# A change to a kernel

A Trainium2 kernel in Tile for eight cores. Each change is traced through the code before it is run; then its result is given, and at the end why.

## The inputs

From the reference program:

~~~python
kernel_name = 'mk_hybrid_d1_jaxref_r8_64bb93'
~~~

The reference program's inputs, by name, type and shape, before any split over the cores:

~~~text
L0_attn_a_x: bfloat16 [8, 512, 128]
L0_attn_a_Wq: bfloat16 [128, 128]
L0_attn_a_Wk: bfloat16 [128, 128]
L0_attn_a_Wv: bfloat16 [128, 128]
L0_attn_a_Wb: bfloat16 [16, 128]
L0_attn_a_Wo: bfloat16 [128, 128]
L0_attn_a_conv_q: bfloat16 [128, 4]
L0_attn_a_conv_k: bfloat16 [128, 4]
L0_attn_a_conv_v: bfloat16 [128, 4]
L0_attn_a_o_norm_w: bfloat16 [8]
L0_attn_b_Wq: bfloat16 [128, 128]
L0_attn_b_Wk: bfloat16 [128, 128]
L0_attn_b_Wv: bfloat16 [128, 128]
L0_attn_b_Wo: bfloat16 [128, 128]
L0_attn_b_bo: bfloat16 [128]
L0_ffn_Wg: bfloat16 [128, 8]
L0_ffn_W1: bfloat16 [8, 128, 256]
L0_ffn_W2: bfloat16 [8, 256, 128]
~~~

## The kernel

This version passes the check below.

~~~python
import heapq
import numpy as np
import ml_dtypes
from concourse import mybir
BF = mybir.dt.bfloat16
F32 = mybir.dt.float32
ACT = mybir.ActivationFunctionType
ALU = mybir.AluOpType
def input_shard_spec():
    return {"L0_attn_a_x": (("core_a", "core_b", "hbm"), None, None)}
def _const_tables():
    p = np.arange(128)
    i32 = np.arange(32)
    first = {"ident": np.eye(128)}
    cols = {}
    e16 = np.zeros((128, 128))
    e16[:16] = (np.arange(16)[:, None] == p[None, :] // 8)
    first["e16"] = e16
    cols["blk"] = (p[:, None] // 8 == p[None, :] // 8) * 1.0
    h4 = ((p // 8) % 4)[:, None] == np.arange(4)[None, :]
    cols["mask512"] = np.repeat(h4 * 1.0, 128, axis=1)
    cols["strict_b"] = -1.0 * (i32[None, :] > (p[:, None] % 32))
    low = 1.0 * (i32[None, :] >= (p[:, None] % 32))
    cols["low_x"] = np.concatenate([low * (p[:, None] // 32 == g) for g in range(4)], axis=1)
    cols["nmaskx"] = -cols["blk"]
    cols["maskh"] = ((p // 8) % 4)[:, None] == (np.arange(32) // 8)[None, :]
    cols["blkm"] = cols["blk"] / 8.0
    cols["mask8"] = (p[:, None] // 8 == np.arange(16)[None, :]) * 1.0
    cols["caus"] = 1.0 * (p[None, :] >= p[:, None])
    out = []
    for t in (first, cols):
        off, n = {}, 0
        for k, v in t.items():
            off[k] = (n, v.shape[1])
            n += v.shape[1]
        out.append((np.concatenate(list(t.values()), axis=1).astype(ml_dtypes.bfloat16), off))
    return out
LAZY = []
class Buf:
    def __init__(self, shape, dt, name, space="S", tile=None, avail=0.0, long=False, tag=None, bufs=1, shared=False):
        self.shape, self.dt, self.name, self.space, self.tile, self.avail, self.long = shape, dt, name, space, tile, avail, long
        self.rd, self.wr, self.last = [], [], None
        self.tag, self.bufs, self.shared = tag, bufs, shared
        if space == "S" and tile is None and tag is None:
            LAZY.append(self)
    def __getitem__(self, idx):
        return View(self, ())[idx]
class View:
    def __init__(self, buf, chain, box=None):
        self.buf, self.chain, self.box = buf, chain, box
    def _add(self, item, box=None):
        return View(self.buf, self.chain + (item,), box or self.box)
    def __getitem__(self, idx):
        box = None
        if self.box is None:
            t = idx if isinstance(idx, tuple) else (idx,)
            box = []
            for d, n in enumerate(self.buf.shape):
                if d < len(t):
                    i = t[d]
                    box.append((i, i + 1) if isinstance(i, int) else i.indices(n)[:2])
                else:
                    box.append((0, n))
        return self._add(("i", idx), box)
    def __getattr__(self, name):
        if name.startswith("_"):
            raise AttributeError(name)
        def call(*a, **k):
            return self._add(("c", name, a, k))
        return call
    def real(self):
        v = self.buf.tile
        for it in self.chain:
            v = v[it[1]] if it[0] == "i" else getattr(v, it[1])(*it[2], **it[3])
        return v
def _real(x):
    return x.real() if isinstance(x, View) else x
class Op:
    __slots__ = ("alts", "pre", "succ", "npre", "prio", "bias", "bufs", "slots", "end", "eng", "start", "pe_cost", "idx", "ready", "n", "end0", "tagged", "outn", "cols", "locks", "floor", "mode")
class Rec:
    def __init__(self, nc):
        self.nc, self.ops, self.group, self.bias = nc, [], None, 0.0
    def add(self, alts, outs, ins, slots=0, cost=0.0):
        if self.group is not None and self.group.alts:
            op = self.group
            old = op.alts[0]
            op.alts = [(old[0], old[1] + [alts[0][1]], old[2] + alts[0][2])]
            op.slots += slots
        else:
            op = self.group if self.group is not None else Op()
            op.alts = [(e, [f], c) for e, f, c in alts]
            op.tagged, op.locks = set(), set()
            op.pre, op.succ, op.bufs, op.slots, op.bias = {}, [], set(), slots, self.bias
            op.idx = len(self.ops)
            op.cols = op.floor = 0.0
            op.mode = None
            self.ops.append(op)
        for v, w in [(v, False) for v in ins] + [(v, True) for v in outs]:
            b = v.buf
            box = v.box
            if b.space == "P" and b.tile is None:
                op.bufs.add(b)
            if b.tag is not None:
                op.tagged.add(b)
            if b.shared:
                op.locks.add(b)
            pe = alts[0][0] == "PE"
            whole = b.space == "P" and not b.shared
            last = b.last
            if last is not None and last[1] is op and last[2] == w and last[0] == box:
                continue
            b.last = (box, op, w)
            for obox, o in b.wr:
                if o is not op and ((whole and pe != (o.alts[0][0] == "PE")) or all(s < e2 and s2 < e for (s, e), (s2, e2) in zip(box, obox))):
                    op.pre[o] = 0 if w and not op.pre.get(o, 0) else 1
            if w:
                for obox, o in b.rd:
                    if o is not op and ((whole and pe != (o.alts[0][0] == "PE")) or all(s < e2 and s2 < e for (s, e), (s2, e2) in zip(box, obox))):
                        op.pre.setdefault(o, 0)
                b.wr.append((box, op))
            else:
                if whole:
                    for obox, o in b.rd:
                        if o is not op:
                            op.pre.setdefault(o, 0)
                b.rd.append((box, op))
        return op
    def grp(self):
        rec = self
        class G:
            def __enter__(s):
                rec.group = Op()
                rec.group.alts = None
            def __exit__(s, *a):
                rec.group = None
        return G()
PE_NS = 0.65
SWITCH = 5.0
XPE = (1, 1, 1, 1)
QKX = ("DVE", "Pool")
BIAS = [[13500.0] * 6, [9000.0] * 6, [4500.0] * 6, [0.0] * 6]
TICK = 3413.3
WEIGH = {"DVE": 0.0, "ACT": 0.3}
def order(ops, nbanks, fetch=True):
    raw_lat = {
        ("PE", "PE"): 0.0, ("PE", "ACT"): 197.0, ("PE", "DVE"): 197.0, ("PE", "Pool"): 197.0, ("PE", "SP"): 197.0,
        ("ACT", "ACT"): 145.0, ("ACT", "DVE"): 152.0, ("ACT", "PE"): 188.0, ("ACT", "Pool"): 170.0, ("ACT", "SP"): 150.0,
        ("DVE", "DVE"): 127.0, ("DVE", "ACT"): 128.0, ("DVE", "PE"): 165.0, ("DVE", "Pool"): 157.0, ("DVE", "SP"): 150.0,
        ("Pool", "Pool"): 98.0, ("Pool", "DVE"): 75.0, ("Pool", "ACT"): 75.0, ("Pool", "PE"): 110.0, ("Pool", "SP"): 110.0,
    }
    def lat(a, b, raw):
        if a == b and not raw:
            return 0.0
        return raw_lat[a, b]
    for op in ops:
        op.succ = []
        op.npre = len(op.pre)
        op.ready = {}
        op.end = None
    for op in ops:
        for o in op.pre:
            o.succ.append(op)
    for op in reversed(ops):
        c = min(a[2] for a in op.alts)
        if op.slots:
            c = max(c, op.slots * 14.25)
        best = 0.0
        e = op.alts[0][0]
        for s in op.succ:
            best = max(best, s.n + lat(e, s.alts[0][0], s.pre[op]))
        op.n = best + c
    for op in ops:
        op.prio = op.n + op.bias
    engines = ["PE", "ACT", "DVE", "Pool", "SP"]
    free = {e: 0.0 for e in engines}
    ready = {e: [] for e in engines}
    bank_free = [0.0] * nbanks
    held = {}
    bank_of = {}
    left = {}
    for op in ops:
        for b in op.bufs:
            left[b] = left.get(b, 0) + 1
    seq = []
    slot_pos, block_start = 62, [-1e9, -3650.0]
    tick_cols = {}
    last_mode = 128
    def push(op):
        for a in op.alts:
            ready[a[0]].append(op)
    for op in ops:
        if op.npre == 0:
            push(op)
    cache = {}
    ndone = 0
    total = len(ops)
    while ndone < total:
        best = None
        nfree = sorted(bank_free)
        for e in engines:
            cand = None
            for op in ready[e]:
                key = (op.idx, e)
                t0 = cache.get(key)
                if t0 is None:
                    t0 = 0.0
                    for o, raw in op.pre.items():
                        t0 = max(t0, o.end + lat(o.eng, e, raw))
                    t0 = max(t0, op.end0)
                    cache[key] = t0
                t = max(t0, free[e])
                if op.slots and op.mode != last_mode:
                    t = max(t, free[e] + 108.5)
                for b in op.locks:
                    for e2, o in held.get(b, {}).items():
                        if e2 != e:
                            t = max(t, o.end + raw_lat[e2, e])
                need = [b for b in op.bufs if b not in bank_of]
                if need:
                    k = len(need) + (2 if any(b.long for b in need) else 0)
                    t = max(t, nfree[k - 1] + 150.0)
                if t > 1e11:
                    continue
                if cand is None:
                    cand = [(t, op)]
                else:
                    cand.append((t, op))
            if not cand:
                continue
            tm = min(c[0] for c in cand)
            lim = max(tm, free[e]) + 1.0
            if e == "PE":
                lim += 110.0
                t, op = max((c for c in cand if c[0] <= lim), key=lambda c: c[1].prio - SWITCH * (c[0] - tm))
            else:
                t, op = max((c for c in cand if c[0] <= lim), key=lambda c: c[1].prio)
            if best is None or t < best[0]:
                best = (t, op, e)
        if best is None:
            raise RuntimeError("no unit can start")
        t, op, e = best
        cost = [a for a in op.alts if a[0] == e][0][2]
        if len(op.alts) > 1:
            ch = []
            for a in op.alts:
                t2 = max(cache.get((op.idx, a[0]), t), free[a[0]], t)
                ch.append((t2 + a[2] * (1.0 + WEIGH.get(a[0], 0.0)), t2, a[0], a[2]))
            _, t, e, cost = min(ch, key=lambda c: c[0])
        for b in op.bufs:
            if b not in bank_of:
                i = min(range(nbanks), key=lambda i: bank_free[i])
                bank_of[b] = i
                bank_free[i] = 1e12
        if e == "PE" and op.slots:
            k = int((t + 8600.0) / TICK)
            warm = tick_cols.get(k - 1, 0.0) >= 3060.0
            hot = warm and tick_cols.get(k - 2, 0.0) >= 3060.0
            rate = 0.52 if hot else (0.435 if warm else 0.834)
            cost = max(op.floor, op.cols * rate)
        if e == "PE" and op.slots and fetch:
            s = op.slots
            per = cost / s
            cur = t
            while s > 0:
                room = 256 - slot_pos % 256
                k = min(s, room)
                cur += k * per
                s -= k
                slot_pos += k
                if slot_pos % 256 == 0:
                    cur = max(cur, block_start[-1] + 3650.0)
                    block_start.append(cur)
            end = cur
        else:
            end = t + cost
        op.start, op.end, op.eng = t, end, e
        if op.slots:
            last_mode = op.mode
        if e == "PE":
            k = int((end + 8600.0) / TICK)
            tick_cols[k] = tick_cols.get(k, 0.0) + op.cols
        for b in op.locks:
            held.setdefault(b, {})[e] = op
        free[e] = end
        for b in op.bufs:
            left[b] -= 1
            if left[b] == 0:
                bank_free[bank_of[b]] = end
        for a in op.alts:
            ready[a[0]].remove(op)
        seq.append((t, len(seq), op, e, [(b, bank_of[b]) for b in op.bufs]))
        ndone += 1
        for s_ in op.succ:
            s_.npre -= 1
            if s_.npre == 0:
                push(s_)
    seq.sort(key=lambda r: (r[0], r[1]))
    return seq, max(r[2].end for r in seq)
def kernel(tc, ins, outs):
    nc = tc.nc
    out = outs[0]
    P = "L0_attn_a_"
    (tab1, off1), (tab2, off2) = _const_tables()
    ctab1 = nc.inline_tensor(tab1, name="ctab1")
    ctab2 = nc.inline_tensor(tab2, name="ctab2")
    NB = 5
    R = Rec(nc)
    LAZY.clear()
    with (
        tc.sbuf_pool(name="cst", bufs=1) as cp,
        tc.psum_pool(name="ps", bufs=1) as ps1,
    ):
        nc.scalar.preload_act_table_set("silu_and_others")
        def load(shape, name, src, eng, avail, dt=BF, view=None):
            t = cp.tile(shape, dt, name=name)
            eng.dma_start(out=t[:] if view is None else view(t), in_=src)
            return Buf(shape, dt, name, tile=t, avail=avail)
        def load_x(t, avail):
            return load([128, 128], f"x_in{t}", ins[P + "x"][0, 128 * t:128 * t + 128, :], nc.sync, avail)
        x_in = [load_x(0, 2300), load_x(1, 3020), None, None]
        ct1 = load([128, tab1.shape[1]], "ct1", ctab1[:, :], nc.scalar, 2850)
        wn, cwb = {}, {}
        for i, (k, cv) in enumerate([("Wk", "conv_k"), ("Wq", "conv_q"), ("Wv", "conv_v")]):
            wn[k] = load([128, 128], "n_" + k, ins[P + k][:, :], nc.sync, 3200 + 700 * i)
            cwb[k] = load([128, 128, 4], "cwb_" + k, ins[P + cv][:, :].rearrange("o j -> (o j)").partition_broadcast(128), nc.scalar, 3700 + 700 * i,
                          view=lambda t: t[:].rearrange("p o j -> p (o j)"))
        wb = load([16, 128], "wb", ins[P + "Wb"][:, :], nc.sync, 5200)
        ct2 = load([128, tab2.shape[1]], "ct2", ctab2[:, :], nc.sync, 6700)
        for t in (2, 3):
            x_in[t] = load_x(t, 7000)
        def C(k):
            if k in off1:
                o, n = off1[k]
                return ct1[:, o:o + n]
            o, n = off2[k]
            return ct2[:, o:o + n]
        ident = C("ident")
        wlist = [("aWo", P + "Wo"), ("bWq", "L0_attn_b_Wq"), ("bWk", "L0_attn_b_Wk"), ("bWv", "L0_attn_b_Wv"), ("bWo", "L0_attn_b_Wo")]
        for k, src in wlist:
            wn[k] = load([128, 128], "n_" + k, ins[src][:, :], nc.sync, 8500)
        onw = load([128, 1], "onw", ins[P + "o_norm_w"][:].unsqueeze(0).to_broadcast([16, 8]).unsqueeze(2), nc.sync, 9300)
        wg = load([128, 8], "wg", ins["L0_ffn_Wg"][:, :], nc.sync, 9300)
        bo = load([128, 128], "bo", ins["L0_attn_b_bo"][:].partition_broadcast(128), nc.sync, 9300)
        w1 = load([128, 8, 128, 2], "w1", ins["L0_ffn_W1"].rearrange("e d f -> d e f"), nc.sync, 11500,
                  view=lambda t: t[:].rearrange("d e p c -> d e (p c)"))
        w2 = load([128, 8, 2, 128], "w2", ins["L0_ffn_W2"].rearrange("e (p c) d -> p e c d", c=2), nc.sync, 13000)
        eng_of = {"PE": nc.tensor, "ACT": nc.scalar, "DVE": nc.vector, "Pool": nc.gpsimd}
        def views(xs):
            return [x for x in xs if isinstance(x, View)]
        def emit_of(e, m, a, k):
            def go():
                getattr(eng_of[e], m)(*[_real(x) for x in a], **{n: _real(x) for n, x in k.items()})
            return go
        def rec(alts, n_out=1, extra_w=(), extra_r=(), slots=0, cols=0.0, cols_w=True, mode=None):
            e, m, a, k, c = alts[0]
            outs_ = views(a[:n_out]) + views([k.get("accum_out")]) + list(extra_w)
            ins_ = views(a[n_out:]) + views([v for n, v in k.items() if n != "accum_out"]) + list(extra_r)
            op = R.add([(e, emit_of(e, m, a, k), c) for e, m, a, k, c in alts], outs_, ins_, slots=slots)
            av = max([v.buf.avail for v in ins_] + [0.0])
            op.cols += cols
            op.mode = mode
            op.floor += (25.0 if cols_w else 6.25) if slots else 0.0
            op.outn = outs_[0].buf.name if outs_ else None
            avail_of[op.idx] = max(avail_of.get(op.idx, 0.0), av)
            return op
        avail_of = {}
        def sb(shape, dt, name, tag=None, bufs=1):
            cnt[0] += 1
            return Buf(shape, dt, f"{name}_{cnt[0]}", tag=tag, bufs=bufs)
        cnt = [0]
        def bank(dt=F32, long=False):
            cnt[0] += 1
            return Buf([128, 512], dt, f"bk{cnt[0]}", space="P", long=long)
        def dve(m, n, *a, rate=1.04, base=67.0, **k):
            return rec([("DVE", m, a, k, base + rate * n)])
        def multi(engines, m, n, *a, rate=1.04, **k):
            alts = []
            for e in engines:
                if e == "DVE":
                    alts.append((e, m, a, k, 67.0 + rate * n))
                else:
                    alts.append((e, m, a, k, 110.0 + (3.0 if m == "tensor_scalar" else 2.16) * n))
            return rec(alts)
        def act(m, n, *a, psum=True, **k):
            return rec([("ACT", m, a, k, (51.0 if psum else 93.0) + n * 0.84)])
        def pool(m, n, *a, rate=2.16, base=110.0, **k):
            return rec([("Pool", m, a, k, base + rate * n)])
        def mm(o, l, r, n, conc=1, mode=None, **k):
            return rec([("PE", "matmul", (o, l, r), k, max(27.0, n * PE_NS) if conc == 1 else max(7.0, n * PE_NS / conc))], slots=2, cols=n / conc, cols_w=conc == 1, mode=mode or (128 if conc == 1 else 32))
        def tr(o, i):
            return rec([("PE", "transpose", (o, i, ident), {}, 128 * PE_NS)], slots=2, cols=128.0, mode=128)
        def copy(n, o, i, psum=True, engines=("ACT",)):
            alts = []
            for e in engines:
                if e == "ACT":
                    alts.append(("ACT", "copy", (o, i), {}, (51.0 if psum else 93.0) + n * 0.84))
                elif e == "DVE":
                    alts.append(("DVE", "tensor_copy", (o, i), {}, 67.0 + n * (1.04 if psum else 0.3)))
                else:
                    alts.append(("Pool", "tensor_copy", (o, i), {}, 110.0 + n * 1.0))
            return rec(alts)
        eps5 = Buf([128, 1], F32, "eps5", tile=cp.tile([128, 1], F32, name="eps5"))
        nc.gpsimd.memset(eps5.tile[:], 1e-5)
        epsn = Buf([128, 1], F32, "epsn", tile=cp.tile([128, 1], F32, name="epsn"))
        nc.gpsimd.memset(epsn.tile[:], 1e-18)
        epso = Buf([128, 1], F32, "epso", tile=cp.tile([128, 1], F32, name="epso"))
        nc.gpsimd.memset(epso.tile[:], 8e-6)
        nhalf = Buf([128, 4], F32, "nhalf", tile=cp.tile([128, 4], F32, name="nhalf"))
        nc.gpsimd.memset(nhalf.tile[:], -0.5)
        def held(name):
            t_ = ps1.tile([128, 512], F32, name=name)
            nc.vector.memset(t_[:, 0:256], 0.0)
            return Buf([128, 512], F32, name, space="P", tile=t_, shared=True)
        accb = held("acc")
        s_ps, kv_ps = accb[:, 0:32], accb[:, 64:208]
        resb = [held(f"res{i}") for i in range(2)]
        res = [resb[t % 2][:, 128 * (t // 2):128 * (t // 2) + 128] for t in range(4)]
        xnT = Buf([128, 515], BF, "xnT", tile=cp.tile([128, 515], BF, name="xnT"))
        nc.gpsimd.memset(xnT.tile[:, 0:3], 0.0)
        vps = []
        for t in range(4):
            vps.append(Buf([128, 16, 9], BF, f"vp{t}", tile=cp.tile([128, 16, 9], BF, name=f"vp{t}")))
            nc.gpsimd.memset(vps[t].tile[:], 1.0)
        junk = Buf([128, 512], BF, "junk", tile=cp.tile([128, 512], BF, name="junk"))
        nc.gpsimd.memset(junk.tile[:].bitcast(F32), 0.0)
        def add_res(t, l, r, n=128):
            mm(res[t], l, r, n, start=False, stop=True, skip_group_check=True)
        table = Buf([1], F32, "acttable", tile=0)
        def bc(ap, shape):
            return ap.to_broadcast(shape)
        def c32(ap):
            return ap.rearrange("p (c i) -> p c i", i=32)
        u8 = lambda ap: ap.rearrange("p (u d) -> p u d", d=8)
        G = [slice(32 * g, 32 * g + 32) for g in range(4)]
        def tanh(o, i, n):
            rec([("ACT", "activation", (o, i, ACT.Tanh), dict(scale=0.5), 51 + n * 0.84)], extra_r=[table[0:1]])
        def table_set(name):
            rec([("ACT", "preload_act_table_set", (name,), {}, 1290.0)], extra_w=[table[0:1]])
        def lnexp(o, i, fn, n, psum=True, **k):
            rec([("ACT", "activation", (o, i, fn), k, (51 if psum else 93) + (90 if "bias" in k else 0) + n * 0.84)], extra_r=[table[0:1]])
        def stats(x, mv):
            st_ = sb([128, 6], F32, "st")
            dve("bn_stats", 128, st_[:], x)
            dve("bn_aggr", 6, mv, st_[:])
        def norm_T(x, mv, rs, dst, engines=("DVE",)):
            xn = sb([128, 128], BF, "xn")
            multi(engines, "tensor_scalar", 128, xn[:], x, mv[:, 0:1], rs, rate=1.95, op0=ALU.subtract, op1=ALU.mult)
            tp = bank(BF)
            tr(tp[:, 0:128], xn[:])
            copy(128, dst, tp[:, 0:128], engines=("ACT", "DVE"))
        def ln1(t):
            mv = sb([128, 2], F32, "mv1")
            stats(x_in[t][:], mv[:])
            ve = sb([128, 1], F32, "ve")
            dve("tensor_scalar", 1, ve[:], mv[:, 1:2], 1e-5, None, op0=ALU.add)
            rs = sb([128, 1], F32, "rs1")
            rec([("Pool", "tensor_tensor", (rs[:], ve[:], nhalf[:, 0:1]), dict(op=ALU.pow), 505.0)])
            norm_T(x_in[t][:], mv, rs[:], xnT[:, 3 + 128 * t:131 + 128 * t], ("DVE", "Pool"))
        wc = {}
        def conv_weights(k):
            pw = bank(BF)
            tr(pw[:, 0:128], wn[k][:])
            wc[k] = sb([128, 4, 128], BF, "c_" + k)
            dve("tensor_tensor", 512, wc[k][:], bc(pw[:, 0:128].unsqueeze(1), [128, 4, 128]), cwb[k][:].rearrange("p o j -> p j o"), op=ALU.mult)
        wbe = sb([128, 128], BF, "wbe")
        kq = [sb([128, 4, 2, 32], BF, "kq") for t in range(4)]
        kh = [sb([128, 128], BF, "kh") for t in range(4)]
        vb = [sb([128, 128], BF, "vb") for t in range(4)]
        kqm = [sb([128, 4, 4, 64], BF, "kqm") for t in range(4)]
        kt = [sb([128, 3, 128], BF, "kt") for t in range(4)]
        sil = [sb([128, 3, 128], BF, "sil") for t in range(4)]
        beta = [sb([128, 128], BF, "beta") for t in range(4)]
        def project(t):
            z = bank()
            for i, k in enumerate(("Wk", "Wq", "Wv")):
                with R.grp():
                    for j in range(4):
                        mm(z[:, 128 * i:128 * i + 128], wc[k][:, j, :], xnT[:, 128 * t + j:128 * t + j + 128], 128, start=(j == 0), stop=(j == 3), skip_group_check=True)
            mm(z[:, 384:512], wbe[:], xnT[:, 3 + 128 * t:131 + 128 * t], 128, start=True, stop=True, skip_group_check=True)
            rec([("ACT", "activation", (sil[t][:].rearrange("p a b -> p (a b)"), z[:, 0:384], ACT.Silu), {}, 372.0)], extra_r=[table[0:1]])
            th = sb([128, 128], BF, "th")
            tanh(th[:], z[:, 384:512], 128)
            dve("tensor_scalar", 128, beta[t][:], th[:], 0.5, 0.5, rate=0.26, op0=ALU.mult, op1=ALU.add)
        def norm_tile(t):
            sq = sb([128, 2, 128], BF, "sq")
            dve("tensor_tensor", 256, sq[:], sil[t][:, 0:2, :], sil[t][:, 0:2, :], rate=0.52, op=ALU.mult)
            ss = bank()
            mm(ss[:, 0:256], C("blk"), sq[:].rearrange("p a b -> p (a b)"), 256, start=True, stop=True)
            lg = sb([128, 256], F32, "lg")
            lnexp(lg[:], ss[:, 0:256], ACT.Ln, 256, bias=epsn[:])
            rn = sb([128, 2, 128], F32, "rn")
            lnexp(rn[:].rearrange("p a b -> p (a b)"), lg[:], ACT.Exp, 256, psum=False, scale=-0.5)
            dve("scalar_tensor_tensor", 128, kh[t][:], rn[:, 0, :], 1e6, sil[t][:, 0, :], op0=ALU.min, op1=ALU.mult)
            dve("scalar_tensor_tensor", 128, kq[t][:, :, 1, :], c32(rn[:, 1, :]), 1e6, c32(sil[t][:, 1, :]), op0=ALU.min, op1=ALU.mult)
            dve("tensor_tensor", 128, kq[t][:, :, 0, :], c32(kh[t][:]), c32(beta[t][:]), rate=0.52, op=ALU.mult)
            multi(("DVE", "Pool") if t > 1 else ("DVE",), "tensor_tensor", 1024, kqm[t][:], bc(kq[t][:].rearrange("p c k i -> p c (k i)").unsqueeze(2), [128, 4, 4, 64]),
                  bc(C("mask512").rearrange("p (h b) -> p h b", b=128)[:, :, 0:64].unsqueeze(1), [128, 4, 4, 64]), rate=0.52, op=ALU.mult)
            dve("tensor_tensor", 128, vb[t][:], sil[t][:, 2, :], beta[t][:], rate=0.52, op=ALU.mult)
            dve("transpose", 128, kt[t][:, 0, :], kq[t][:, :, 0, :])
            dve("transpose", 128, kt[t][:, 1, :], vb[t][:])
            dve("transpose", 128, kt[t][:, 2, :], kh[t][:])
        class D:
            pass
        def warm():
            wb_ = bank()
            for i in range(3):
                mm(wb_[:], junk[:, 0:128], junk[:], 512, start=True, stop=True)
            sink = sb([128, 8], F32, "sink")
            copy(8, sink[:], wb_[:, 0:8], engines=("ACT",))
        st = [D() for _ in range(4)]
        def delta_tile(t):
            q, b = t // 2, t % 2
            d = st[t]
            tt = slice(b * 128, (b + 1) * 128)
            B = sb([128, 16, 32], BF, "B", f"B{t}", 3)
            A = sb([128, 16, 48], BF, "AX", f"AX{t}", 3)
            qk = sb([128, 16, 32], BF, "qk")
            d.qk = sb([128, 16, 4, 32], BF, "qkx")
            pool("tensor_copy", 128, A[:, :, 32:40], u8(kt[t][:, 0, :]), rate=1.0)
            pool("tensor_copy", 128, A[:, :, 40:48], u8(kt[t][:, 1, :]), rate=1.0)
            for i in range(2):
                g1 = bank()
                with R.grp():
                    for c in (2 * i, 2 * i + 1):
                        for g in range(4):
                            mm(g1[G[g], (c % 2) * 256:(c % 2) * 256 + 256], kh[t][G[g], c * 32:c * 32 + 32],
                               kqm[t][G[g], c, :, :].rearrange("p h i -> p (h i)"), 256, conc=4, start=True, stop=True)
                v = g1[:].rearrange("p (u k i) -> p u k i", k=2, i=32)
                r = slice(8 * i, 8 * i + 8)
                if t < 2:
                    dve("tensor_tensor", 256, B[:, r, :], v[:, :, 0, :], bc(C("strict_b").unsqueeze(1), [128, 8, 32]), op=ALU.mult)
                else:
                    act("copy", 256, B[:, r, :], v[:, :, 0, :])
                    pool("tensor_tensor", 256, B[:, r, :], B[:, r, :], bc(C("strict_b").unsqueeze(1), [128, 8, 32]), op=ALU.mult)
                act("copy", 256, qk[:, r, :], v[:, :, 1, :])
                dve("transpose", 256, A[:, r, 0:32], B[:, r, :])
                multi(QKX, "tensor_tensor", 1024, d.qk[:, r], bc(qk[:, r, :].unsqueeze(2), [128, 8, 4, 32]),
                      bc(C("low_x").rearrange("p (g i) -> p g i", i=32).unsqueeze(1), [128, 8, 4, 32]), rate=0.52, op=ALU.mult)
            for lev in range(4):
                An = sb([128, 16, 48], BF, "AX", f"AX{t}", 3)
                Bn = sb([128, 16, 32], BF, "B", f"B{t}", 3)
                for i in range(2):
                    p = bank()
                    r = slice(i * 8, i * 8 + 8)
                    v = p[:, 0:384].rearrange("p (u k) -> p u k", k=48)
                    for h in range(2):
                        with R.grp():
                            if h == 0 and XPE[t]:
                                for g in range(4):
                                    mm(v[G[g], :, 32:48], ident[G[g], G[g]], A[G[g], r, 32:48], 128, conc=4, start=True, stop=False, skip_group_check=True)
                            for u in range(4 * h, 4 * h + 4):
                                for g in range(4):
                                    mm(p[G[g], u * 48:u * 48 + 48], B[G[g], 8 * i + u, :], A[G[g], 8 * i + u, :], 48, conc=4, start=not XPE[t], stop=True, skip_group_check=True)
                    if XPE[t]:
                        copy(384, An[:, r, :], v)
                    else:
                        copy(256, An[:, r, 0:32], v[:, :, 0:32])
                        dve("tensor_tensor", 128, An[:, r, 32:48], v[:, :, 32:48], A[:, r, 32:48], op=ALU.add)
                    dve("transpose", 256, Bn[:, r, :], An[:, r, 0:32])
                A, B = An, Bn
            wu = sb([128, 2, 4, 32], BF, "wu")
            p = bank()
            for h in range(4):
                with R.grp():
                    if h == 0:
                        for g in range(4):
                            mm(p[G[g], 0:256].rearrange("p (u x) -> p u x", x=16), ident[G[g], G[g]], A[G[g], :, 32:48], 256, conc=4, start=True, stop=False, skip_group_check=True)
                    for u in range(4 * h, 4 * h + 4):
                        for g in range(4):
                            mm(p[G[g], u * 16:u * 16 + 16], B[G[g], u, :], A[G[g], u, 32:48], 16, conc=4, start=False, stop=True, skip_group_check=True)
            copy(256, wu[:].rearrange("p w c (h d) -> p w (c h) d", d=8), p[:, 0:256].rearrange("p (u w d) -> p w u d", w=2, d=8), engines=("ACT", "DVE"))
            pp = bank()
            with R.grp():
                for c in range(4):
                    cc = slice(c * 32, c * 32 + 32)
                    for g in range(4):
                        mm(pp[G[g], 256 + 64 * c:320 + 64 * c], kt[t][G[g], 2, cc], wu[G[g], :, c, :], 64, conc=4, start=True, stop=True)
            with R.grp():
                for u in range(16):
                    mm(pp[:, 0:256].rearrange("p (w u d) -> p w u d", w=2, d=8)[:, :, u, :], d.qk[:, u].rearrange("p g i -> p (g i)"),
                       wu[:, :, u // 4, 8 * (u % 4):8 * (u % 4) + 8], 16, start=True, stop=True)
            pws = sb([128, 4, 2, 32], BF, "pws")
            act("copy", 256, pws[:].rearrange("p c w k -> p (c w k)"), pp[:, 256:512])
            pts = sb([128, 4, 32], BF, "pts")
            dve("transpose", 128, pts[:], pws[:, :, 0, :])
            d.pt = sb([128, 4, 4, 32], BF, "pt")
            multi(("DVE", "Pool"), "tensor_tensor", 512, d.pt[:], bc(pts[:].unsqueeze(2), [128, 4, 4, 32]), bc(C("nmaskx").rearrange("p (g k) -> p g k", k=32).unsqueeze(1), [128, 4, 4, 32]), rate=0.52, op=ALU.mult)
            d.rb = sb([128, 4, 32], BF, "rb")
            multi(("DVE", "Pool"), "tensor_tensor", 128, d.rb[:], pws[:, :, 1, :], bc(C("maskh").unsqueeze(1), [128, 4, 32]), rate=0.52, op=ALU.mult)
            d.ot = sb([128, 256], F32, "ot")
            dve("transpose", 256, d.ot[:], pp[:, 0:256])
            d.qt = sb([128, 4, 32], BF, "qt")
            multi(("DVE", "Pool"), "tensor_tensor", 128, d.qt[:], kq[t][:, :, 1, :], c32(d.ot[:, 0:128]), op=ALU.subtract)
        s_sb = [None]
        sbd = [None]
        def scan_tile(t):
            q, b = t // 2, t % 2
            d = st[t]
            po = bank(long=True)
            for c in range(4):
                cc = 4 * t + c
                if cc > 0:
                    mm(po[:, c * 32:c * 32 + 32], sbd[0][:].rearrange("p h d -> p (h d)"), d.qt[:, c, :], 32, start=True, stop=True)
                if cc < 15:
                    with R.grp():
                        mm(s_ps, ident, d.rb[:, c, :], 32, start=False, stop=True, skip_group_check=True)
                        if cc > 0:
                            mm(s_ps, d.pt[:, c, :, :].rearrange("p g k -> p (g k)"), s_sb[0][:], 32, start=False, stop=True, skip_group_check=True)
                    s_sb[0] = sb([128, 32], BF, "s_sb")
                    copy(32, s_sb[0][:], s_ps, engines=("DVE",))
                    sbd[0] = sb([128, 4, 32], BF, "sbd")
                    pool("tensor_tensor", 128, sbd[0][:], bc(s_sb[0][:].unsqueeze(1), [128, 4, 32]), C("blk").rearrange("p (g k) -> p g k", k=32), op=ALU.mult)
            o = d.ot
            o0 = 160 if t == 0 else 128
            dve("tensor_tensor", 128, o[:, o0:256], o[:, o0:256], po[:, o0 - 128:128], op=ALU.add)
            osq = sb([128, 128], BF, "osq")
            multi(("DVE", "Pool"), "tensor_tensor", 128, osq[:], o[:, 128:256], o[:, 128:256], op=ALU.mult)
            pm = bank()
            mm(pm[:, 0:128], C("blkm"), osq[:], 128, start=True, stop=True)
            lg = sb([128, 128], F32, "olg")
            lnexp(lg[:], pm[:, 0:128], ACT.Ln, 128, bias=epso[:])
            rn = sb([128, 128], F32, "orn")
            lnexp(rn[:], lg[:], ACT.Exp, 128, psum=False, scale=-0.5)
            onp = sb([128, 128], BF, "onp")
            multi(("DVE", "Pool"), "tensor_tensor", 128, onp[:], o[:, 128:256], rn[:], op=ALU.mult)
            add_res(t, onp[:], wt["aWo"][:])
        wt = {}
        def weights_T(ks):
            onws = sb([128, 1], F32, "onws")
            for k in ks:
                pw = bank(BF)
                tr(pw[:, 0:128], wn[k][:])
                wt[k] = sb([128, 128], BF, "t_" + k)
                if k == "aWo":
                    dve("tensor_scalar", 1, onws[:], onw[:], 1.0, None, op0=ALU.mult)
                    act("activation", 128, wt[k][:], pw[:, 0:128], ACT.Copy, scale=onws[:])
                else:
                    act("copy", 128, wt[k][:], pw[:, 0:128])
        def ln_T(x):
            mv = sb([128, 2], F32, "mv")
            stats(x, mv[:])
            lg = sb([128, 1], F32, "lnl")
            lnexp(lg[:], mv[:, 1:2], ACT.Ln, 1, psum=False, bias=eps5[:])
            rs = sb([128, 1], F32, "lnr")
            lnexp(rs[:], lg[:], ACT.Exp, 1, psum=False, scale=-0.5)
            xt = sb([128, 128], BF, "xt")
            norm_T(x, mv, rs[:], xt[:])
            return xt
        def ffn_tile(t):
            xt = ln_T(res[t])
            pl = bank()
            mm(pl[:, 0:8], xt[:], wg[:], 27, start=True, stop=True)
            m8 = sb([128, 8], F32, "m8")
            dve("max", 8, m8[:], pl[:, 0:8])
            nm = sb([128, 1], F32, "nm")
            dve("tensor_scalar", 1, nm[:], m8[:, 0:1], -1.0, None, op0=ALU.mult)
            ex = sb([128, 8], F32, "ex")
            lnexp(ex[:], pl[:, 0:8], ACT.Exp, 8, bias=nm[:])
            em = sb([128, 8], F32, "em")
            den = sb([128, 1], F32, "den")
            dve("scalar_tensor_tensor", 8, em[:], pl[:, 0:8], m8[:, 1:2], ex[:], base=130.0, op0=ALU.is_ge, op1=ALU.mult, accum_out=den[:])
            rd = sb([128, 1], F32, "rd")
            dve("reciprocal", 2, rd[:], den[:])
            cb = sb([128, 8], BF, "cb")
            dve("tensor_scalar", 8, cb[:], em[:], rd[:], None, base=130.0, op0=ALU.mult)
            for i in range(2):
                pc = bank()
                with R.grp():
                    for e in range(4):
                        mm(pc[:, e * 128:e * 128 + 128], bc(cb[:, 4 * i + e:4 * i + e + 1], [128, 128]), ident, 128, start=True, stop=True)
                xs = sb([128, 4, 128], BF, "xs", f"xs{t}", 2)
                if i == 0 or t == 3:
                    dve("tensor_tensor", 512, xs[:], pc[:].rearrange("p (e t) -> p e t", t=128), bc(xt[:].unsqueeze(1), [128, 4, 128]), op=ALU.mult)
                else:
                    act("copy", 512, xs[:].rearrange("p e t -> p (e t)"), pc[:])
                    pool("tensor_tensor", 512, xs[:], xs[:], bc(xt[:].unsqueeze(1), [128, 4, 128]), op=ALU.mult)
                for k in range(2):
                    ph = bank()
                    h = sb([128, 2, 2, 128], BF, "h", f"h{t}", 4)
                    with R.grp():
                        for e in range(2):
                            for f in range(2):
                                o = (e * 2 + f) * 128
                                mm(ph[:, o:o + 128], w1[:, 4 * i + 2 * k + e, :, f], xs[:, 2 * k + e, :], 128, start=True, stop=True)
                    hv = h[:].rearrange("p a b c -> p (a b c)")
                    rec([("ACT", "activation", (hv, ph[:], ACT.Relu), {}, 478.0),
                         ("DVE", "tensor_scalar", (hv, ph[:], 0.0, None), dict(op0=ALU.max), 600.0)])
                    with R.grp():
                        for e in range(2):
                            ee = 4 * i + 2 * k + e
                            for f in range(2):
                                add_res(t, h[:, e, f, :], w2[:, ee, f, :])
        kvs = [None]
        def la_tile(t):
            xt = ln_T(res[t])
            ont = sb([128, 128], BF, "ont")
            xb_ = xt[:]
            pq = bank()
            with R.grp():
                mm(pq[:, 0:128], wt["bWq"][:], xb_, 128, start=True, stop=True)
                mm(pq[:, 128:256], wt["bWk"][:], xb_, 128, start=True, stop=True)
                mm(pq[:, 256:384], xb_, wt["bWk"][:], 128, start=True, stop=True)
                mm(pq[:, 384:512], xb_, wt["bWv"][:], 128, start=True, stop=True)
            ex = sb([128, 384], BF, "lex")
            lnexp(ex[:], pq[:, 0:384], ACT.Exp, 384)
            ex1 = sb([128, 384], BF, "lex1")
            dve("tensor_scalar", 384, ex1[:], ex[:], 1.0, None, rate=0.26, op0=ALU.min)
            phi = sb([128, 384], BF, "phi")
            dve("scalar_tensor_tensor", 384, phi[:], pq[:, 0:384], 0.0, ex1[:], op0=ALU.max, op1=ALU.add)
            vp = vps[t]
            act("copy", 128, vp[:, :, 0:8], pq[:, 384:512].rearrange("p (h d) -> p h d", d=8))
            qm = sb([128, 4, 128], BF, "qm")
            dve("tensor_tensor", 512, qm[:], bc(phi[:, 0:128].unsqueeze(1), [128, 4, 128]), C("mask512").rearrange("p (a b) -> p a b", b=128), rate=0.52, op=ALU.mult)
            pts = []
            for g in range(4):
                pg = bank()
                mm(pg[:], phi[G[g], 128:256], qm[G[g], :, :].rearrange("p a b -> p (a b)"), 512, conc=4, mode=33, start=True, stop=True)
                pt = sb([128, 4, 128], BF, "lpt")
                if g == 0 or (t == 3 and g == 2):
                    dve("tensor_tensor", 512, pt[:], pg[:].rearrange("p (a b) -> p a b", b=128), bc(C("caus").unsqueeze(1), [128, 4, 128]), op=ALU.mult)
                else:
                    act("copy", 512, pt[:].rearrange("p a b -> p (a b)"), pg[:])
                    rec([("Pool", "affine_select", (pt[:], pt[:]), dict(pattern=[[0, 4], [1, 128]], base=0, channel_multiplier=-1, compare_op=ALU.is_ge, fill=0.0), 580.0)])
                pts.append(pt)
            po = bank(long=True)
            if t > 0:
                mm(po[:, 0:144], phi[:, 0:128], kvs[0][:].rearrange("p h d -> p (h d)"), 144, start=True, stop=False, skip_group_check=True)
            for g in range(4):
                with R.grp():
                    for h in range(4 * g, 4 * g + 4):
                        mm(po[:, 9 * h:9 * h + 9], pts[h // 4][:, h % 4, :], vp[:, h, :], 27, start=(t == 0), stop=True, skip_group_check=True)
            if t < 3:
                mm(kv_ps, phi[:, 256:384], vp[:].rearrange("p h d -> p (h d)"), 144, start=False, stop=True, skip_group_check=True)
                kvs[0] = sb([128, 16, 9], BF, "kvs")
                dve("tensor_tensor", 144, kvs[0][:], kv_ps.rearrange("p (h d) -> p h d", d=9), bc(C("mask8").unsqueeze(2), [128, 16, 9]), op=ALU.mult)
            ov = po[:, 0:144].rearrange("p (h d) -> p h d", d=9)
            dn = sb([128, 16], F32, "dn")
            dve("tensor_scalar", 16, dn[:], ov[:, :, 8], 1e-5, None, op0=ALU.add)
            rc = sb([128, 16], F32, "rc")
            dve("reciprocal", 16, rc[:], dn[:], base=150)
            on = sb([128, 16, 8], BF, "lon")
            dve("tensor_tensor", 128, on[:], ov[:, :, 0:8], bc(rc[:].unsqueeze(2), [128, 16, 8]), op=ALU.mult)
            tp = bank(BF)
            tr(tp[:, 0:128], on[:].rearrange("p h d -> p (h d)"))
            act("copy", 128, ont[:], tp[:, 0:128])
            add_res(t, ident, bo[:])
            add_res(t, ont[:], wt["bWo"][:])
        mine = [Buf([128, 128], BF, f"mine{t}", tile=cp.tile([128, 128], BF, name=f"mine{t}")) for t in range(4)]
        every = [cp.tile([128, 8, 128], BF, name=f"every{t}") for t in range(4)]
        def send(t):
            def go():
                with tc.collective(replica_groups=[list(range(8))], shared_outs=[every[t][:]], sems=1) as cc:
                    (recv,) = cc.sems
                    cc.remote_dma_broadcast_einops(every[t][:], mine[t].tile[:], remote_sem=recv, repeat="R p f -> S p R f")
                    cc.wait_inc(recv, 16, acquire=[every[t][:]])
                nc.sync.dma_start(out=out[:, 128 * t:128 * t + 128, :].rearrange("r p d -> p r d"), in_=every[t][:])
            R.add([("SP", go, 5000.0)], [], [mine[t][:]])
        def at(t, stage=0):
            R.bias = BIAS[t][stage]
        at(0)
        warm()
        ln1(0)
        conv_weights("Wk")
        conv_weights("Wq")
        conv_weights("Wv")
        pw = bank()
        mm(pw[:, 0:128], wb[:], ct1[0:16, off1["e16"][0]:off1["e16"][0] + 128], 128, start=True, stop=True)
        act("copy", 128, wbe[:], pw[:, 0:128])
        project(0)
        at(1)
        ln1(1)
        project(1)
        at(0)
        table_set("natural_log_exp_and_others")
        norm_tile(0)
        at(1)
        norm_tile(1)
        at(2)
        table_set("silu_and_others")
        for t in (2, 3):
            at(t)
            ln1(t)
            project(t)
        at(2)
        table_set("natural_log_exp_and_others")
        norm_tile(2)
        at(3)
        norm_tile(3)
        weights_T(["aWo", "bWq", "bWk", "bWv", "bWo"])
        for t in range(4):
            at(t)
            add_res(t, ident, x_in[t][:])
            at(t, 1)
            delta_tile(t)
            at(t, 2)
            scan_tile(t)
            at(t, 3)
            ffn_tile(t)
            at(t, 4)
            la_tile(t)
            at(t, 5)
            ffn_tile(t)
            copy(128, mine[t][:], res[t], engines=("DVE", "ACT"))
            send(t)
        for op in R.ops:
            op.end0 = avail_of.get(op.idx, 0.0)
        seq, length = order(R.ops, NB)
        print("predicted", length, "units", len(R.ops))
        EngT = mybir.EngineType
        def place(v_buf, i):
            if v_buf.tile is None:
                v_buf.tile = ps1.tile([128, 512], v_buf.dt, name=v_buf.name, tag=f"b{i}")
        for b in LAZY:
            b.tile = cp.tile(b.shape, b.dt, name=b.name)
        with tc.manual_schedule(engines={EngT.PE, EngT.Activation, EngT.DVE, EngT.Pool}):
            for t, _, op, e, banks in seq:
                for b, i in banks:
                    place(b, i)
                for b in sorted(op.tagged, key=lambda b: b.name):
                    if b.tile is None:
                        b.tile = cp.tile(b.shape, b.dt, name=b.name, tag=b.tag, bufs=b.bufs)
                for f in [a for a in op.alts if a[0] == e][0][1]:
                    f()
~~~

## The check

Each version is built for the chip and then run in the instruction-level simulator with its race detector on. The run must end, and the outputs must be finite and agree with the reference within bounds. A version can fail by a data race, a semaphore race, a deadlock, NaN or inf, wrong values, a read of memory that it has not written, or a refusal by the build. The simulator fills memory that was never written with NaN and refuses most reads of bytes that still belong to an earlier tile. Tile gives a tile its slot at its first write; tiles of one tag take their slots in the order in which the code first writes them, while other ready work may be reordered; a deadlock over slots is found when the kernel is built.

## Change 1, to the kernel above

~~~diff
--- before.py
+++ after.py
@@ -136,8 +136,12 @@
         return G()
 PE_NS = 0.65
 SWITCH = 5.0
-XPE = (1, 1, 1, 1)
-QKX = ("DVE", "Pool")
+CWR = 0.52
+WAIT = 20.0
+LOOK = 150.0
+PLAN = 0
+XPE = (1, 0, 0, 0)
+QKX = ("Pool",)
 BIAS = [[13500.0] * 6, [9000.0] * 6, [4500.0] * 6, [0.0] * 6]
 TICK = 3413.3
 WEIGH = {"DVE": 0.0, "ACT": 0.3}
@@ -229,11 +233,9 @@
                 continue
             tm = min(c[0] for c in cand)
             lim = max(tm, free[e]) + 1.0
-            if e == "PE":
-                lim += 110.0
-                t, op = max((c for c in cand if c[0] <= lim), key=lambda c: c[1].prio - SWITCH * (c[0] - tm))
-            else:
-                t, op = max((c for c in cand if c[0] <= lim), key=lambda c: c[1].prio)
+            lim += 110.0 if e == "PE" else LOOK
+            sw = SWITCH if e == "PE" else WAIT
+            t, op = max((c for c in cand if c[0] <= lim), key=lambda c: c[1].prio - sw * (c[0] - tm))
             if best is None or t < best[0]:
                 best = (t, op, e)
         if best is None:
@@ -317,15 +319,17 @@
             return Buf(shape, dt, name, tile=t, avail=avail)
         def load_x(t, avail):
             return load([128, 128], f"x_in{t}", ins[P + "x"][0, 128 * t:128 * t + 128, :], nc.sync, avail)
-        x_in = [load_x(0, 2300), load_x(1, 3020), None, None]
-        ct1 = load([128, tab1.shape[1]], "ct1", ctab1[:, :], nc.scalar, 2850)
+        AV = {"n_Wk": 3030, "cwb_Wk": 3720, "n_Wq": 3930, "cwb_Wq": 4430, "n_Wv": 4610, "cwb_Wv": 5100, "x1": 5000, "wb": 5530, "ct2": 6730}
+        x_in = [load_x(0, 2300), None, None, None]
+        ct1 = load([128, tab1.shape[1]], "ct1", ctab1[:, :], nc.scalar, 2830)
         wn, cwb = {}, {}
         for i, (k, cv) in enumerate([("Wk", "conv_k"), ("Wq", "conv_q"), ("Wv", "conv_v")]):
-            wn[k] = load([128, 128], "n_" + k, ins[P + k][:, :], nc.sync, 3200 + 700 * i)
-            cwb[k] = load([128, 128, 4], "cwb_" + k, ins[P + cv][:, :].rearrange("o j -> (o j)").partition_broadcast(128), nc.scalar, 3700 + 700 * i,
+            wn[k] = load([128, 128], "n_" + k, ins[P + k][:, :], nc.sync, AV["n_" + k])
+            cwb[k] = load([128, 128, 4], "cwb_" + k, ins[P + cv][:, :].rearrange("o j -> (o j)").partition_broadcast(128), nc.scalar, AV["cwb_" + k],
                           view=lambda t: t[:].rearrange("p o j -> p (o j)"))
-        wb = load([16, 128], "wb", ins[P + "Wb"][:, :], nc.sync, 5200)
-        ct2 = load([128, tab2.shape[1]], "ct2", ctab2[:, :], nc.sync, 6700)
+        x_in[1] = load_x(1, AV["x1"])
+        wb = load([16, 128], "wb", ins[P + "Wb"][:, :], nc.sync, AV["wb"])
+        ct2 = load([128, tab2.shape[1]], "ct2", ctab2[:, :], nc.sync, AV["ct2"])
         for t in (2, 3):
             x_in[t] = load_x(t, 7000)
         def C(k):
@@ -399,6 +403,8 @@
                 else:
                     alts.append(("Pool", "tensor_copy", (o, i), {}, 110.0 + n * 1.0))
             return rec(alts)
+        junk = Buf([128, 512], BF, "junk", tile=cp.tile([128, 512], BF, name="junk"))
+        nc.gpsimd.memset(junk.tile[:].bitcast(F32), 0.0)
         eps5 = Buf([128, 1], F32, "eps5", tile=cp.tile([128, 1], F32, name="eps5"))
         nc.gpsimd.memset(eps5.tile[:], 1e-5)
         epsn = Buf([128, 1], F32, "epsn", tile=cp.tile([128, 1], F32, name="epsn"))
@@ -421,8 +427,6 @@
         for t in range(4):
             vps.append(Buf([128, 16, 9], BF, f"vp{t}", tile=cp.tile([128, 16, 9], BF, name=f"vp{t}")))
             nc.gpsimd.memset(vps[t].tile[:], 1.0)
-        junk = Buf([128, 512], BF, "junk", tile=cp.tile([128, 512], BF, name="junk"))
-        nc.gpsimd.memset(junk.tile[:].bitcast(F32), 0.0)
         def add_res(t, l, r, n=128):
             mm(res[t], l, r, n, start=False, stop=True, skip_group_check=True)
         table = Buf([1], F32, "acttable", tile=0)
@@ -451,17 +455,17 @@
         def ln1(t):
             mv = sb([128, 2], F32, "mv1")
             stats(x_in[t][:], mv[:])
-            ve = sb([128, 1], F32, "ve")
-            dve("tensor_scalar", 1, ve[:], mv[:, 1:2], 1e-5, None, op0=ALU.add)
             rs = sb([128, 1], F32, "rs1")
-            rec([("Pool", "tensor_tensor", (rs[:], ve[:], nhalf[:, 0:1]), dict(op=ALU.pow), 505.0)])
+            rec([("Pool", "scalar_tensor_tensor", (rs[:], mv[:, 1:2], 1e-5, nhalf[:, 0:1]), dict(op0=ALU.add, op1=ALU.pow), 505.0)])
             norm_T(x_in[t][:], mv, rs[:], xnT[:, 3 + 128 * t:131 + 128 * t], ("DVE", "Pool"))
         wc = {}
         def conv_weights(k):
             pw = bank(BF)
             tr(pw[:, 0:128], wn[k][:])
             wc[k] = sb([128, 4, 128], BF, "c_" + k)
-            dve("tensor_tensor", 512, wc[k][:], bc(pw[:, 0:128].unsqueeze(1), [128, 4, 128]), cwb[k][:].rearrange("p o j -> p j o"), op=ALU.mult)
+            wsb = sb([128, 128], BF, "wsb")
+            act("copy", 128, wsb[:], pw[:, 0:128])
+            dve("tensor_tensor", 512, wc[k][:], bc(wsb[:].unsqueeze(1), [128, 4, 128]), cwb[k][:].rearrange("p o j -> p j o"), rate=CWR, op=ALU.mult)
         wbe = sb([128, 128], BF, "wbe")
         kq = [sb([128, 4, 2, 32], BF, "kq") for t in range(4)]
         kh = [sb([128, 128], BF, "kh") for t in range(4)]
@@ -493,8 +497,12 @@
             dve("scalar_tensor_tensor", 128, kh[t][:], rn[:, 0, :], 1e6, sil[t][:, 0, :], op0=ALU.min, op1=ALU.mult)
             dve("scalar_tensor_tensor", 128, kq[t][:, :, 1, :], c32(rn[:, 1, :]), 1e6, c32(sil[t][:, 1, :]), op0=ALU.min, op1=ALU.mult)
             dve("tensor_tensor", 128, kq[t][:, :, 0, :], c32(kh[t][:]), c32(beta[t][:]), rate=0.52, op=ALU.mult)
-            multi(("DVE", "Pool") if t > 1 else ("DVE",), "tensor_tensor", 1024, kqm[t][:], bc(kq[t][:].rearrange("p c k i -> p c (k i)").unsqueeze(2), [128, 4, 4, 64]),
-                  bc(C("mask512").rearrange("p (h b) -> p h b", b=128)[:, :, 0:64].unsqueeze(1), [128, 4, 4, 64]), rate=0.52, op=ALU.mult)
+            for i in range(2 if t == 0 else 1):
+                n = 512 if t == 0 else 1024
+                cs = slice(2 * i, 2 * i + 2) if t == 0 else slice(0, 4)
+                nch = n // 256
+                multi(("DVE", "Pool") if t > 1 else ("DVE",), "tensor_tensor", n, kqm[t][:, cs], bc(kq[t][:, cs].rearrange("p c k i -> p c (k i)").unsqueeze(2), [128, nch, 4, 64]),
+                      bc(C("mask512").rearrange("p (h b) -> p h b", b=128)[:, :, 0:64].unsqueeze(1), [128, nch, 4, 64]), rate=0.52, op=ALU.mult)
             dve("tensor_tensor", 128, vb[t][:], sil[t][:, 2, :], beta[t][:], rate=0.52, op=ALU.mult)
             dve("transpose", 128, kt[t][:, 0, :], kq[t][:, :, 0, :])
             dve("transpose", 128, kt[t][:, 1, :], vb[t][:])
@@ -767,25 +775,29 @@
         mm(pw[:, 0:128], wb[:], ct1[0:16, off1["e16"][0]:off1["e16"][0] + 128], 128, start=True, stop=True)
         act("copy", 128, wbe[:], pw[:, 0:128])
         project(0)
-        at(1)
-        ln1(1)
-        project(1)
-        at(0)
-        table_set("natural_log_exp_and_others")
-        norm_tile(0)
-        at(1)
-        norm_tile(1)
-        at(2)
-        table_set("silu_and_others")
-        for t in (2, 3):
-            at(t)
-            ln1(t)
-            project(t)
-        at(2)
-        table_set("natural_log_exp_and_others")
-        norm_tile(2)
+        if PLAN == 0:
+            at(1)
+            ln1(1)
+            project(1)
+            groups = [(0, 1), (2, 3)]
+        elif PLAN == 1:
+            groups = [(0,), (1, 2, 3)]
+        else:
+            groups = [(0,), (1,), (2, 3)]
+        for gi, grp in enumerate(groups):
+            if gi:
+                at(grp[0])
+                table_set("silu_and_others")
+                for t in grp:
+                    at(t)
+                    ln1(t)
+                    project(t)
+            at(grp[0])
+            table_set("natural_log_exp_and_others")
+            for t in grp:
+                at(t)
+                norm_tile(t)
         at(3)
-        norm_tile(3)
         weights_T(["aWo", "bWq", "bWk", "bWv", "bWo"])
         for t in range(4):
             at(t)
~~~

### Trace

1. Hunks in order.
 - Constants: `CWR`, `WAIT`, `LOOK` and `PLAN=0` are added. `XPE` becomes (1,0,0,0) and `QKX` becomes ("Pool",).
 - `order`: non-PE engines now choose within a 150 ns window with a penalty of 20 per ns.
 - Loads: `x_in[1]` is loaded later and the availability numbers come from `AV`.
 - `junk` and its memset move ahead of `eps5`.
 - `ln1`: `ve` is removed, and one Pool `scalar_tensor_tensor` writes `rs`.
 - `conv_weights`: a new SBUF tile `wsb` is copied from bank `pw`.
 - `norm_tile`: the `kqm` product for t=0 is cut into two chunk pairs.
 - Main body: the table groups become a loop.

2. Does the selection rule still give a legal order? Each candidate's t is at least every predecessor's `o.end` plus latency, at least `free[e]`, and at least `nfree[k-1] + 150` for a new bank. The window only lets a later t be taken. An engine's next op starts at or after `free[e]=end`, so sorting on `(t, len(seq))` keeps queue order and dependencies. For an op with alternatives, `t2` is the maximum of the cached ready time, `free[a]` and t. That holds as before.

3. Can the five banks be exhausted with nobody able to finish? `z` is taken at the `Wk` group and then waits for `wc["Wq"]`, `wc["Wv"]` and `wbe`, each of which needs a `pw`. At most four `z` exist, which leaves one bank for `pw` or `tp`, and each of those is freed by one copy. A long `po` needs three free banks, so two remain after it is taken. `pp` waits for `d.qk`, a Pool product that takes no bank. The "no unit can start" error is not reached by this route.

4. Loads. `x_in = [load_x(0, 2300), None, None, None]`, then `x_in[1] = load_x(1, AV["x1"])`, then t=2 and t=3. All four are set before `ln1`. The keys used are `n_`/`cwb_` for Wk, Wq and Wv, plus `x1`, `wb` and `ct2`, and every one is present. `avail` steers planning only; Tile makes the actual waits. `junk` is still filled before `warm()` records its matmuls.

5. `rs`. The call is `(rs[:], mv[:, 1:2], 1e-5, nhalf[:, 0:1])` with add then pow, so (var + 1e-5)^-0.5, the same value as before. `rec` takes views from `a[1:]`, so both `mv` and `nhalf` are inputs; `mv` comes from `bn_aggr`. All operands are SBUF fp32, so Pool's ban on PSUM is not touched. Is the three-operand form accepted on Pool? Pool already runs `tensor_tensor` with pow. The Trainium skill does not say whether this form is refused there, so a small build risk stays open.

6. `wsb`. `act("copy", 128, wsb[:], pw[:, 0:128])` reads the bf16 bank and writes [128,128]. The DVE product reads it broadcast to [128,4,128] against `cwb` viewed as `p j o`, which is also [128,4,128]. Each `sb` call has its own counter name, so the three `wsb` tiles do not share a slot. Growth is 768 bytes, less the removed `ve` tiles. The value was already bf16 in `pw`, so nothing is rounded anew.

7. `kqm`, t=0. For i=0 `cs=slice(0,2)` and nch=2: `kq[t][:, cs]` is [128,2,2,32], flattened to [128,2,64] and broadcast to [128,2,4,64], which matches `kqm[t][:, cs]` and the mask. i=1 covers chunks 2 and 3. For t=1..3 the slice is 0:4 with nch=4. The readers are `kqm[t][G[g], c, :, :]` with c in (2i, 2i+1), and the box test finds the right half. All bytes are written before being read.

8. `XPE` = 0 for t=1..3. The identity matmuls vanish and the products use `start=True`. Each writes `p[G[g], u*48:u*48+48]` from row group g, so row tile g meets only quadrant g; no two row tiles share a bank and quadrant. A later `start=True` clears the quadrant's bits but not its data (the Trainium skill's "PSUM — Partial Sum Buffer"), and no product accumulates afterwards, so columns already written survive. Then `copy(256, An[:, r, 0:32], ...)` on ACT and the DVE add `v[:, :, 32:48] + A[:, r, 32:48]` into `An[:, r, 32:48]`. This gives X + B^T X, the sum the PE formed before. It has one PSUM input and one SBUF input, and the output is bf16 in SBUF. All 48 columns are written before the next level reads `A[..., :]`.

9. ACT and DVE both read bank `p`: a collision? `if whole:` in `Rec.add` adds a predecessor for every earlier read of the buffer, so the add follows the copy in the plan, and Tile orders two engines on one bank. `An` is written in disjoint column boxes. This closes.

10. Tags. `AX{t}` and `B{t}` have three slots and five tiles each. `order` does not model slot reuse; tiles are created at first use in the sequence. The fourth AX tile (output of lev=2) takes the initial A's slot. Could half 0 get there before half 1 has read the initial A? Dependencies are per half, so nothing forbids it outright. A level costs about 250 (PE) + 197 + 266 (copy) + 152 + 333 (transpose) + 165, near 1360 ns. Half 0 would need about 3200 ns of lead over half 1's first matmuls.

11. What could hold half 1 back so long? For t=2,3 its B mask product is on Pool, and `d.qk` is now Pool-only at 110 + 2.16*1024 = 2322 ns. One such op ahead of half 1's mask costs 2322 ns, less than 3200. Two in a row (half 0's `d.qk` and another tile's) would exceed it. The priority `op.n` of the mask is larger than that of `d.qk`, since the mask feeds four levels and `d.qk` only the final product. Once both are ready, the mask goes first within its tile; higher-biased tiles can still jump in. On PE and DVE the lagging half has the larger `n` too. For t=0,1 the mask is on DVE, and the `kqm` split delays half 1 by only about 333 ns. An overtaking by three levels is possible on paper, not shown.

12. `h{t}` with 4 slots and `xs{t}` with 2: the second `ffn_tile` depends on `la_tile`, which reads `res[t]` after all first-pass `add_res` calls. Reuse finds the old readers already emitted.

13. Main loop with `PLAN=0`: groups (0,1) and (2,3). The record order is project 0, project 1, ln table, norms 0 and 1, silu table, projects 2 and 3, ln table, norms 2 and 3. Each table op writes `table[0:1]`, and Silu, Tanh, Ln and Exp read it, so the order is the old one. `weights_T` still follows under `at(3)`. `send` is untouched.

14. Weighing. Values, bytes, banks and shapes all close. What remains is a schedule-dependent slot cycle on `AX`/`B` for t=2,3 (step 11), ranked first, and acceptance of the Pool form (step 5). The riskiest new access is the DVE read of `A[:, r, 32:48]` and write of `An[:, r, 32:48]`. It is closed by `dve("tensor_tensor", 128, An[:, r, 32:48], v[:, :, 32:48], A[:, r, 32:48], op=ALU.add)`, whose views put both tiles in the dependency record. The forecast is a pass.

Verdict before the run: it passes the check (chance of passing: 80 in 100).

### Result

The version was refused by the build.

~~~text
ValueError: I-526: Engine Pool is invalid for TensorScalarPtr instruction. Must be DVE. A scalar_tensor_tensor runs only on the Vector engine (DVE), and the compiler refuses the program. Use nc.vector.scalar_tensor_tensor
~~~

## Trying a fix

Step 5 left this form open. The message's `scalar_tensor_tensor`, refused on Pool as TensorScalarPtr, is the `rs` call in `ln1`; every other one goes through `dve`. The repair needs separate add and pow; the DVE `ve` add and Pool `tensor_tensor` pow already passed in the kernel above.

~~~diff
--- before.py
+++ after.py
@@ -457,5 +457,7 @@
             stats(x_in[t][:], mv[:])
             rs = sb([128, 1], F32, "rs1")
-            rec([("Pool", "scalar_tensor_tensor", (rs[:], mv[:, 1:2], 1e-5, nhalf[:, 0:1]), dict(op0=ALU.add, op1=ALU.pow), 505.0)])
+            ve = sb([128, 1], F32, "ve")
+            dve("tensor_scalar", 1, ve[:], mv[:, 1:2], 1e-5, None, op0=ALU.add)
+            rec([("Pool", "tensor_tensor", (rs[:], ve[:], nhalf[:, 0:1]), dict(op=ALU.pow), 505.0)])
             norm_T(x_in[t][:], mv, rs[:], xnT[:, 3 + 128 * t:131 + 128 * t], ("DVE", "Pool"))
         wc = {}
~~~

Both instruction forms were accepted before, and `ve` is recorded as written by DVE and read by Pool, so the value stays (var + 1e-5)^-0.5. Four small `ve` tiles return, a negligible space cost. The build refusal may have hidden the slot cycle on `AX` and `B` from steps 10 and 11, since slots are judged later and the plan shifts slightly. That is the main remaining risk; a pass is more likely. Chance of passing: 80 in 100.

The patched version passed the check.

The run confirms that the split pair builds and that the rest of change 1 passes, in the simulator and not on a chip. The patch cures the fault for the check. It gives up the fusion in `ln1` and restores the DVE add; no other call needs mending. "The repair needs separate add and pow" is too strong: `ln_T` in this kernel forms (var + 1e-5)^-0.5 without pow, by Ln with bias `eps5` and then Exp with scale -0.5, which no run tried in `ln1`.

## Why change 1 failed

The deciding rule comes from the message: a `scalar_tensor_tensor` runs only on the Vector engine, wherever its operands lie. The first kernel was protected because it split the work, with the add on DVE and a two-input `tensor_tensor` on Pool. The new entry offers Pool as its one alternative, and `ln1` runs for all four tiles, so no schedule avoids the refused instruction.

On a chip. The build refuses this version, so no program exists and nothing reaches a chip.

The trace in hindsight. Step 5 reached the line, then left it as "a small build risk". It checked value, memory and dtype, but its nearest evidence, "Pool already runs `tensor_tensor` with pow", concerns another opcode. The printed code gave a hint: every other `scalar_tensor_tensor` (`kh`, `kq`, `em`, `phi`) goes through `dve`, while `multi` and `pool` carry only `tensor_tensor`, `tensor_scalar` and `tensor_copy`. That pattern is no proof, but it made this a new pairing of engine and instruction, and one present on every schedule. Step 14 nevertheless ranked it below the slot cycle on `AX`/`B`.

The patched version has the same `AX`/`B` lines and was built, so that cycle did not occur in its schedule. Step 11 also errs in a detail: the `kqm` split exists only for t=0, so it delays nothing for t=1.

To carry over. When a change fuses two operations into one on another engine, check that this engine accepts the fused instruction itself; legal operands and a legal two-input form there do not show it.
